# A change to a kernel

A Trainium2 kernel in raw Bass. Each change is traced through the code before it is run; then its result is given, and at the end why.

## The inputs

The reference program's inputs, by name, type and shape:

~~~text
x: float32 [4, 512, 512]
ctx_1024: float32 [4, 512, 256]
L0_attn_Wq: float32 [512, 2048]
L0_attn_bq: float32 [2048]
L0_attn_Wk: float32 [512, 128]
L0_attn_bk: float32 [128]
L0_attn_Wv: float32 [512, 128]
L0_attn_bv: float32 [128]
L0_attn_Wo: float32 [2048, 512]
L0_attn_bo: float32 [512]
L0_xattn_Wq: float32 [128, 256]
L0_xattn_bq: float32 [128]
L0_xattn_Wk: float32 [128, 256]
L0_xattn_bk: float32 [128]
L0_ffn_gate_W_packed: int32 [4096, 256]
L0_ffn_gate_scales: float32 [4096, 16]
L0_ffn_up_W_packed: int32 [4096, 256]
L0_ffn_up_scales: float32 [4096, 16]
L0_ffn_down_W_packed: int32 [512, 2048]
L0_ffn_down_scales: float32 [512, 128]
~~~

## The kernel

This version passes the check below. Parts that the changes do not touch are left out, as marked.

~~~python
from contextlib import ExitStack
import numpy as np
import concourse.bass as bass
from concourse import mybir
F32 = mybir.dt.float32
F32R = mybir.dt.float32r
I32 = mybir.dt.int32
ACT = mybir.ActivationFunctionType
ALU = mybir.AluOpType
AX = mybir.AxisListType
P = 128
EPS = 1e-5
def decoder_layer(nc, x_in, ctx_in, wq_in, bq_in, wk_in, bk_in, wv_in, bv_in, wo_in, bo_in, xwq_in, xbq_in, xwk_in,
                  xbk_in, gate_in, gate_s_in, up_in, up_s_in, down_in, down_s_in, out):
    B, S, D = x_in.shape
    C = ctx_in.shape[2]
    HD = wk_in.shape[1]
    H = wq_in.shape[1] // HD
    F = gate_in.shape[0]
    NT = S // P
# ... lines 21 to 24 left out
    TILES = (H + 1) * NT
    XH = H
    LN1, CTX, KEY, VAL, XQ, XK, LN2 = 0, 4, 6, 7, 8, 9, 10
    ITEMS = 14
    LAST = H + 3
    LOOP0, LOOP1 = 4, H - 2
    NG = 256
    NCH = NG // P
    G = F // NG
    STEPS = G * B
    UNITS = 3 * NCH
# ... lines 36 to 39 left out
    def tiles_before(b, h, j=0):
        return b * TILES + h * NT + j
    ctx = ExitStack()
    with ctx:
# ... lines 44 to 74 left out
        h_ready = sem("h_ready")
        bo_added = sem("bo_added")
        held = sem("held")
        item_mm = sem("item_mm")
        item_pre = sem("item_pre")
        item_hi = sem("item_hi")
        item_lo = sem("item_lo")
        wq_hi_made = sem("wq_hi_made")
        wq_lo_made = sem("wq_lo_made")
        wo_hi_made = sem("wo_hi_made")
        wo_lo_made = sem("wo_lo_made")
        q_mm = sem("q_mm")
        q_hi_made = sem("q_hi_made")
        q_lo_made = sem("q_lo_made")
        s_mm = sem("s_mm")
        max_made = sem("max_made")
        exp_made = sem("exp_made")
        rsum_inv = sem("rsum_inv")
        p_normed = sem("p_normed")
        t_mm = sem("t_mm")
        pt_hi_made = sem("pt_hi_made")
        pt_lo_made = sem("pt_lo_made")
        pv_mm = sem("pv_mm")
        at_hi_made = sem("at_hi_made")
        at_lo_made = sem("at_lo_made")
        wo_mm = sem("wo_mm")
        acc_ready = sem("acc_ready")
        att_added = sem("att_added")
        xm_mm = sem("xm_mm")
        xm_added = sem("xm_added")
        scales_times4 = sem("scales_times4")
        dq_shift = sem("dq_shift")
# ... lines 107 to 109 left out
        dq_sum = sem("dq_sum")
        dq_value = sem("dq_value")
        dq_weight = sem("dq_weight")
        w_mm = sem("w_mm")
        w_hi_made = sem("w_hi_made")
        w_lo_made = sem("w_lo_made")
# ... lines 116 to 120 left out
        v_made = sem("v_made")
        in_hi_made = sem("in_hi_made")
        in_lo_made = sem("in_lo_made")
        down_mm = sem("down_mm")
        down_added = sem("down_added")
        stored = sem("stored")
        def mm3(pe, bank, w, m, start, stop):
# ... lines 128 to 133 stand in the diff
            return ap.bitcast(F32)
        def layer_norm_stats(dve, n, xt):
            for t in range(NT):
                dve.bn_stats(stats[:, t, :], xt(t)).then_inc(ln_bn, 1)
            dve.wait_ge(ln_bn, n * NT + NT)
# ... lines 139 to 141 left out
        def layer_norm_scale(dve, n, xt):
            dve.wait_ge(ln_rstd, n + 1)
            for t in range(NT):
                dve.tensor_scalar(hn[:, t, :], xt(t), mv[:, t, 0:1], rstd[:, t:t + 1], ALU.subtract,
                                  ALU.mult).then_inc(h_ready, 1)
# ... lines 147 to 152 left out
        with ExitStack() as att:
# ... lines 154 to 188 left out
            wq_dram = wq_in.rearrange("(c p) (h d) -> p c h d", p=P, d=HD)
            wo_dram = wo_in.rearrange("(h d) n -> d h n", d=HD)
            ctx_dram = ctx_in.rearrange("b (t p) c -> b p t c", p=P)
            x_dram = x_in.rearrange("b (t p) n -> b p t n", p=P)
            SMALL_LOADS = 11
# ... lines 194 to 200 stand in the diff
                with engine.Fori(0, (LOOP1 - LOOP0) // 2) as n:
                    for par in range(2):
                        iteration(b, n * 2 + (LOOP0 + par), par)
                for i in range(LOOP1, last + 1):
                    iteration(b, i, i % 2)
            blk = att.enter_context(nc.Block())
            @blk.sync
            def _(sp):
                for b in range(B):
                    sp.dma_start(x[:, b * NT:(b + 1) * NT, :], x_dram[b]).then_inc(x_loaded, 16)
                    if b == 0:
                        with nc.allow_non_contiguous_dma(reason="biases as columns, once"):
# ... lines 213 to 219 left out
                                (bv[:], bv_in.partition_broadcast(P)),
                                (bo[:], bo_in.partition_broadcast(P)),
                            ):
                                sp.dma_start(dst, src).then_inc(small_loaded, 16)
                            sp.dma_start(bq[:, 0:H // 2], bq_in.rearrange("(h d) -> d h", d=HD)[:, 0:H // 2])\
                              .then_inc(small_loaded, 16)
                            sp.dma_start(bq[:, H // 2:H], bq_in.rearrange("(h d) -> d h", d=HD)[:, H // 2:H])\
# ... lines 227 to 243 stand in the diff
                                   pattern=[[-1, P]], channel_multiplier=1).then_inc(const_made, 1)
                pool.memset(neg_half[:], -0.5).then_inc(const_made, 1)
                pool.wait_ge(const_made, 3)
                def iteration(b, i, par):
# ... lines 248 to 260 stand in the diff
                    layer_norm_rstd(pool, b * 2)
# ... lines 262 to 274 stand in the diff
                    for c in range(CC):
                        mm = pe.transpose(ps_v[:, (n * CC + c) * P:(n * CC + c + 1) * P],
                                          xw[:, n, c * P:(c + 1) * P], ident[:])
                mm.then_inc(once_mm, 1)
                pe.wait_ge(once_lo, 3)
                def transposed_tile(bank, t):
                    for c in range(KC):
                        mm = pe.transpose(bank[:, c * P:(c + 1) * P], hn[:, t, c * P:(c + 1) * P], ident[:])
                    mm.then_inc(item_mm, 1)
                def iteration(b, i, par):
# ... lines 285 to 292 stand in the diff
                            mm.then_inc(t_mm, 1)
# ... lines 294 to 309 stand in the diff
                            if j == KC - 1:
                                mm.then_inc(q_mm, 1)
                        if at_work(i, 1, H + 1):
# ... lines 313 to 328 stand in the diff
                            if last:
                                mm.then_inc(acc_ready, 1)
                            elif j == NT - 1:
                                mm.then_inc(wo_mm, 1)
                    if isinstance(i, int) and i - 4 == H - 1:
# ... lines 334 to 352 stand in the diff
                    mm.then_inc(item_mm, 1)
                    for t in range(NT):
                        for c in range(KC):
                            mm = mm3(pe, ps_v[:, t * P:(t + 1) * P],
# ... lines 357 to 363 stand in the diff
                                     (ctxT[0][:, c, :], ctxT[1][:, c, :]), c == 0, c == CC - 1)
# ... lines 365 to 379 stand in the diff
                                     (hT[0][:, c, t * P:(t + 1) * P], hT[1][:, c, t * P:(t + 1) * P]),
                                     (pT[XH % 2][0][:, c, :], pT[XH % 2][1][:, c, :]), c == 0, c == KC - 1)
# ... lines 382 to 451 stand in the diff
                        tile_hi(b, LN2, t)
            @blk.vector
            def _(dve):
# ... lines 455 to 463 stand in the diff
                dve.wait_ge(once_hi, 2)
                dve.tensor_tensor(xwT[1][:].rearrange("p a c d -> p (a c d)"), ps_v[:],
# ... lines 466 to 472 stand in the diff
                       .then_inc(p_normed, 1)
                def iteration(b, i, par):
                    for j in range(NT):
                        if j == 0 and at_work(i, 2, H + 1):
                            normalise(b, i - 2, par, NT - 1)
                        if j > 0 and at_work(i, 1, H + 1):
# ... lines 479 to 529 stand in the diff
                    dve.wait_ge(bo_added, b * NT + NT)
                    for t in range(NT):
                        dve.wait_ge(acc_ready, b * NT + t + 1)
                        dve.tensor_tensor(x[:, b * NT + t, :], acc[t][:], x[:, b * NT + t, :], ALU.add)\
                           .then_inc(att_added, 1)
                    dve.wait_ge(att_added, b * NT + NT)
                    hold(dve)
                    layer_norm_stats(dve, b * 2 + 1, x_tile(b))
                    layer_norm_scale(dve, b * 2 + 1, x_tile(b))
# ... lines 539 to 545 stand in the diff
            def sb(name, shape, dt=F32):
                return ffn.enter_context(nc.sbuf_tensor(name, shape, dt))
            def pair(name, shape):
                return sb(name + "_hi", shape, F32R), sb(name + "_lo", shape, F32R)
            h3T = pair("h3T", [P, KC, B * S])
            wg = [pair(f"wg{n}", [P, NCH, KC, P]) for n in range(2)]
            wu = [pair(f"wu{n}", [P, NCH, KC, P]) for n in range(2)]
            wd = [pair(f"wd{n}", [P, NCH, D]) for n in range(2)]
            inter = [pair(f"inter{n}", [P, NCH, S]) for n in range(2)]
            act_buf = [sb(f"act_buf{n}", [P, S]) for n in range(NCH)]
# ... lines 556 to 568 left out
            gate_dram = gate_in.rearrange("(g n p) k -> p g n k", p=P, n=NCH)
            up_dram = up_in.rearrange("(g n p) k -> p g n k", p=P, n=NCH)
# ... lines 571 to 574 left out
            def unit_index(g, n):
                return g * UNITS + n
            @blk.sync
            def _(sp):
                with nc.allow_non_contiguous_dma(reason="scales"):
                    sp.dma_start(gate_s[:], gate_s_in.rearrange("(n p) k -> p n k", p=P)).then_inc(scales_loaded, 16)
# ... lines 581 to 587 stand in the diff
                      .then_inc(packed_loaded[0], 16)
                    sp.dma_start(packed[:, 2, :].rearrange("p (t k) -> p t k", t=KC), down_dram[:, g])\
                      .then_inc(packed_loaded[1], 16)
                for b in range(B):
                    sp.wait_ge(down_added, 2 + (G - 1) * B * NT + (b + 1) * NT)
                    sp.dma_start(out_dram[b], x[:, b * NT:(b + 1) * NT, :]).then_inc(stored, 16)
                sp.wait_ge(stored, 16 * B)
            def substeps(emit, engine):
                with engine.Fori(0, G // 2 - 1) as n:
# ... lines 597 to 601 left out
            def _(pool):
                with pool.Fori(0, B) as b:
                    layer_norm_rstd(pool, b + 2 * B)
                pool.wait_ge(scales_times4, 3)
                def unit(g, n, k):
# ... lines 607 to 614 stand in the diff
                        ins = pool.tensor_tensor(dq_w[:, r, :].rearrange("p (k e) -> p k e", e=BLK),
                                                 dq_c[:, r, :].rearrange("p (k e) -> p k e", e=BLK), sc, ALU.mult)
                    else:
                        j = k - 2 * NCH
                        sc = down_s[:, :, bass.ds(g * (NG // BLK) + j * (P // BLK), P // BLK)]\
# ... lines 620 to 623 left out
                    ins.then_inc(dq_weight, 1)
# ... lines 625 to 627 left out
                    if not last_group:
                        for k in UNITS_AT[b]:
                            unit(g + 1, ORDER.index(k), k)
                substeps(emit, pool)
            @blk.tensor
# ... lines 633 to 656 stand in the diff
                                     (h3T[0][:, c, b * S:(b + 1) * S], h3T[1][:, c, b * S:(b + 1) * S]),
                                     c == 0, c == KC - 1)
                        mm.then_inc(gu_mm, 1)
# ... lines 660 to 668 stand in the diff
                        mm = mm3(pe, bank_d[t % 2][:], (i[0][:, n, t * P:(t + 1) * P], i[1][:, n, t * P:(t + 1) * P]),
                                 (wd[gp][0][:, n, :], wd[gp][1][:, n, :]), n == 0, n == NCH - 1)
# ... lines 671 to 677 stand in the diff
                    nb = (b + 1) % B
                    ng, ngp = (g, gp) if nb else (g + 1, 1 - gp)
                    more = nb or not last_group
                    if more:
                        gate_up(ng, ngp, nb, 0)
# ... lines 683 to 692 left out
            def weight_place(k, gp):
                pairs = (wg, wg, wu, wu, wd, wd)[k][gp]
                if k < 2 * NCH:
                    return [w[:, k % NCH].rearrange("p c n -> p (c n)") for w in pairs]
                return [w[:, k - 2 * NCH, :] for w in pairs]
            @blk.scalar
            def _(act):
                act.wait_ge(scales_loaded, 48)
                for s in (gate_s, up_s, down_s):
# ... lines 702 to 732 stand in the diff
                    unit_hi(0, n, k, 0)
                for n in range(NCH):
                    elementwise(0, 0, n)
                def emit(g, gp, b, last_group):
                    nb = (b + 1) % B
# ... lines 738 to 740 left out
                    for n in range(NCH):
# ... lines 742 to 745 left out
                    for n in units:
                        unit_hi(g + 1, n, ORDER[n], 1 - gp)
                substeps(emit, act)
            @blk.vector
            def _(dve):
# ... lines 751 to 760 stand in the diff
                           .then_inc(item_lo, 1)
                def unit_codes(g, n, k):
                    u, r = unit_index(g, n), n % 2
                    if k < 2 * NCH:
                        src = packed[:, k // NCH, (k % NCH) * 256:(k % NCH) * 256 + 256]
                        dst = dq_f[:, r, :].bitcast(I32).rearrange("p (k e) -> p k e", e=2)
                        dve.wait_ge(packed_loaded[0], g * 32 + 32)
                        parts = [(dst[:, :, e], src) for e in range(2)]
                    else:
                        j = k - 2 * NCH
                        src = packed[:, 2, :].rearrange("p (t k) -> p t k", t=KC)[:, :, j * 64:(j + 1) * 64]
# ... lines 772 to 794 stand in the diff
                    u, r = unit_index(g, n), n % 2
                    dve.wait_ge(w_hi_made, u + 1)
                    hi, lo = weight_place(k, gp)
                    dve.tensor_tensor(lo, bank_w[r][:], f32(hi), ALU.subtract).then_inc(w_lo_made, 1)
                def elementwise_z(g, b, n):
                    e = (g * B + b) * NCH + n
# ... lines 801 to 803 left out
                def elementwise_v(g, b, n):
                    e = (g * B + b) * NCH + n
# ... lines 806 to 809 left out
                    dve.scalar_tensor_tensor(out=act_buf[n][:], in0=act_buf[n][:], scalar=0.5, in1=bank_u[n][:],
                                             op0=ALU.mult, op1=ALU.mult).then_inc(v_made, 1)
                def elementwise_lo(g, b, n):
                    e = (g * B + b) * NCH + n
                    dve.wait_ge(in_hi_made, e + 1)
                    i = inter[b % 2]
                    dve.tensor_tensor(i[1][:, n, :], act_buf[n][:], f32(i[0][:, n, :]), ALU.subtract)\
# ... lines 817 to 823 stand in the diff
                    unit_codes(0, n, k)
                    unit_clamp(0, n)
                    unit_value(0, n)
                    unit_lo(0, n, k, 0)
                for n in range(NCH):
# ... lines 829 to 831 left out
                def emit(g, gp, b, last_group):
# ... lines 833 to 836 left out
                    for n in range(NCH):
# ... lines 838 to 873 left out
~~~

## The check

Each version is built for the chip and then run in the instruction-level simulator with its race detector on. The run must end, and the outputs must be finite and agree with the reference within bounds. A version can fail by a data race, a semaphore race, a deadlock, NaN or inf, wrong values, a read of memory that it has not written, or a refusal by the build. The simulator fills memory that was never written with NaN and refuses most reads of bytes that still belong to an earlier tile.

## Change 1, to the kernel above

~~~diff
--- before.py
+++ after.py
@@ -128,6 +128,17 @@
             pe.matmul(bank, w[0], m[0], start=start, stop=False, skip_group_check=True)
             pe.matmul(bank, w[0], m[1], start=False, stop=False, skip_group_check=True)
             return pe.matmul(bank, w[1], m[0], start=False, stop=stop, skip_group_check=True)
+        START = 1
+        pe_started = (item_mm, xm_mm, pv_mm, wo_mm, s_mm, t_mm, q_mm, w_mm, down_mm)
+        act_started = (item_hi, wq_hi_made, wo_hi_made, q_hi_made, at_hi_made, pt_hi_made, exp_made)
+        dve_started = (item_lo, item_pre, xm_added, q_lo_made, at_lo_made, pt_lo_made, max_made, p_normed, dq_shift,
+                       dq_value, w_lo_made, v_made, in_lo_made, h_ready)
+        pool_started = (wq_lo_made, wo_lo_made, dq_sum, dq_weight)
+        def start(engine, sems):
+            for s in sems:
+                engine.sem_inc(s, START)
+        def at_least_0(n):
+            return max(n, 0) if isinstance(n, int) else n
         def hold(engine):
             engine.sem_inc(held, 1)
         def f32(ap):
@@ -194,7 +205,7 @@
             def at_work(i, lag, n):
                 return not isinstance(i, int) or 0 <= i - lag < n
             def before(b, per, h, less):
-                return b * per + (max(h - less, 0) if isinstance(h, int) else h - less)
+                return b * per + at_least_0(h - less)
             def pipeline(engine, b, iteration, first, last):
                 for i in range(first, LOOP0):
                     iteration(b, i, i % 2)
@@ -227,17 +238,18 @@
                               .then_inc(small_loaded, 16)
                 def iteration(b, i, par):
                     if at_work(i, -2, H):
-                        sp.wait_ge(wq_lo_made, before(b, H, i + 2, 1))
+                        sp.wait_ge(wq_lo_made, START + before(b, H, i + 2, 1))
                         sp.dma_start(wq_st[:, par], wq_dram[:, :, i + 2, :]).then_inc(wq_loaded[par], 16)
                     if at_work(i, 1, H):
-                        sp.wait_ge(wo_lo_made, before(b, H, i - 1, 1))
+                        sp.wait_ge(wo_lo_made, START + before(b, H, i - 1, 1))
                         sp.dma_start(wo_st[:, 1 - par], wo_dram[:, i - 1, :]).then_inc(wo_loaded[1 - par], 16)
                 with sp.Fori(0, B) as b:
-                    sp.wait_ge(item_mm, b * ITEMS)
+                    sp.wait_ge(item_mm, START + b * ITEMS)
                     sp.dma_start(ctx_sb[:], ctx_dram[b]).then_inc(ctx_loaded, 16)
                     pipeline(sp, b, iteration, -2, H)
             @blk.gpsimd
             def _(pool):
+                start(pool, pool_started)
                 pool.memset(ident[:], 0.0).then_inc(const_made, 1)
                 pool.wait_ge(const_made, 1)
                 pool.affine_select(out=ident[:], in_=ident[:], compare_op=ALU.not_equal, fill=1.0, base=0,
@@ -248,13 +260,13 @@
                     if at_work(i, -1, H):
                         h = i + 1
                         w = wq[1 - par]
-                        pool.wait_ge(wq_hi_made, b * H + h + 1)
+                        pool.wait_ge(wq_hi_made, START + b * H + h + 1)
                         pool.tensor_tensor(w[1][:], wq_st[:, 1 - par], f32(w[0][:]), ALU.subtract)\
                             .then_inc(wq_lo_made, 1)
                     if at_work(i, 3, H):
                         h = i - 3
                         w = wo[1 - par]
-                        pool.wait_ge(wo_hi_made, b * H + h + 1)
+                        pool.wait_ge(wo_hi_made, START + b * H + h + 1)
                         pool.tensor_tensor(w[1][:], wo_st[:, 1 - par], f32(w[0][:]), ALU.subtract)\
                             .then_inc(wo_lo_made, 1)
                 with pool.Fori(0, B) as b:
@@ -262,13 +274,14 @@
                     for t in range(NT):
                         if t == 0:
                             pool.wait_ge(small_loaded, 16 * SMALL_LOADS)
-                        pool.wait_ge(h_ready, b * 2 * NT + t + 1)
+                        pool.wait_ge(h_ready, START + b * 2 * NT + t + 1)
                         pool.tensor_tensor(x[:, b * NT + t, :], x[:, b * NT + t, :], bo[:], ALU.add)\
                             .then_inc(bo_added, 1)
                     pipeline(pool, b, iteration, -1, LAST)
                     layer_norm_rstd(pool, b * 2 + 1)
             @blk.tensor
             def _(pe):
+                start(pe, pe_started)
                 pe.wait_ge(const_made, 3)
                 pe.wait_ge(small_loaded, 16 * SMALL_LOADS)
                 for n in range(2):
@@ -285,8 +298,8 @@
                     for j in range(NT):
                         if at_work(i, 2, H + 1):
                             h, p = i - 2, par
-                            pe.wait_ge(p_normed, tiles_before(b, h, j + 1))
-                            pe.wait_ge(pt_lo_made, tiles_before(b, h, j))
+                            pe.wait_ge(p_normed, START + tiles_before(b, h, j + 1))
+                            pe.wait_ge(pt_lo_made, START + tiles_before(b, h, j))
                             for c in range(NT):
                                 mm = pe.transpose(ps_t[:, c * P:(c + 1) * P], prob[:, p, j, c * P:(c + 1) * P],
                                                   ident[:])
@@ -294,16 +307,16 @@
                         if at_work(i, 3, H):
                             h, p = i - 3, 1 - par
                             if j == 0:
-                                pe.wait_ge(pt_lo_made, tiles_before(b, h, NT))
-                                pe.wait_ge(at_lo_made, b * H + h)
+                                pe.wait_ge(pt_lo_made, START + tiles_before(b, h, NT))
+                                pe.wait_ge(at_lo_made, START + b * H + h)
                             mm = mm3(pe, ps_v[:], (v[0][:, j, :], v[1][:, j, :]),
                                      (pT[p][0][:, j, :], pT[p][1][:, j, :]), j == 0, j == NT - 1)
                             if j == NT - 1:
                                 mm.then_inc(pv_mm, 1)
                         if at_work(i, 0, H):
                             if j == 0:
-                                pe.wait_ge(wq_lo_made, b * H + i + 1)
-                                pe.wait_ge(q_lo_made, b * H + i)
+                                pe.wait_ge(wq_lo_made, START + b * H + i + 1)
+                                pe.wait_ge(q_lo_made, START + b * H + i)
                             w = wq[par]
                             mm = mm3(pe, ps_q[:], (w[0][:, j, :], w[1][:, j, :]), (hT[0][:, j, :], hT[1][:, j, :]),
                                      j == 0, j == KC - 1)
@@ -313,16 +326,16 @@
                             h, p = i - 1, 1 - par
                             cross = isinstance(i, int) and h == XH
                             if j == 0 and not cross:
-                                pe.wait_ge(q_lo_made, b * H + h + 1)
-                            pe.wait_ge(exp_made, tiles_before(b, h, j))
+                                pe.wait_ge(q_lo_made, START + b * H + h + 1)
+                            pe.wait_ge(exp_made, START + tiles_before(b, h, j))
                             qq, kk = (xq, xk) if cross else (q[p], kT)
                             mm3(pe, ps_s[:], (qq[0][:, j * P:(j + 1) * P], qq[1][:, j * P:(j + 1) * P]),
                                 (kk[0][:], kk[1][:]), True, True).then_inc(s_mm, 1)
                         if at_work(i, 4, H):
                             h, p = i - 4, par
                             if j == 0:
-                                pe.wait_ge(wo_lo_made, b * H + h + 1)
-                                pe.wait_ge(at_lo_made, b * H + h + 1)
+                                pe.wait_ge(wo_lo_made, START + b * H + h + 1)
+                                pe.wait_ge(at_lo_made, START + b * H + h + 1)
                             last = isinstance(i, int) and h == H - 1
                             mm = mm3(pe, acc[j][:], (at[p][0][:, j * P:(j + 1) * P], at[p][1][:, j * P:(j + 1) * P]),
                                      (wo[p][0][:], wo[p][1][:]), False, last)
@@ -334,19 +347,19 @@
                         pe.matmul(ps_v[:], zeros[:, 0:P], zeros[:], start=True, stop=True,
                                   skip_group_check=True).then_inc(wo_mm, 1)
                 with pe.Fori(0, B) as b:
-                    pe.wait_ge(item_lo, b * ITEMS)
-                    for t in range(NT):
-                        pe.wait_ge(h_ready, b * 2 * NT + t + 1)
+                    pe.wait_ge(item_lo, START + b * ITEMS)
+                    for t in range(NT):
+                        pe.wait_ge(h_ready, START + b * 2 * NT + t + 1)
                         transposed_tile(acc[t], t)
                     pe.wait_ge(ctx_loaded, b * 16 + 16)
-                    pe.wait_ge(xm_added, b * NT)
+                    pe.wait_ge(xm_added, START + b * NT)
                     for n, bank in enumerate((ps_s, ps_t)):
                         for m in range(2):
                             for c in range(CC):
                                 mm = pe.transpose(bank[:, (m * CC + c) * P:(m * CC + c + 1) * P],
                                                   ctx_sb[:, 2 * n + m, c * P:(c + 1) * P], ident[:])
                         mm.then_inc(item_mm, 1)
-                    pe.wait_ge(item_lo, b * ITEMS + LN1 + NT)
+                    pe.wait_ge(item_lo, START + b * ITEMS + LN1 + NT)
                     for c in range(KC):
                         mm = mm3(pe, ps_q[:], (wkv_p[0][:, 0, c, :], wkv_p[1][:, 0, c, :]),
                                  (hT[0][:, c, :], hT[1][:, c, :]), c == 0, c == KC - 1)
@@ -357,7 +370,7 @@
                                      (hT[0][:, c, t * P:(t + 1) * P], hT[1][:, c, t * P:(t + 1) * P]),
                                      (wkv_p[0][:, 1, c, :], wkv_p[1][:, 1, c, :]), c == 0, c == KC - 1)
                     mm.then_inc(item_mm, 1)
-                    pe.wait_ge(item_lo, b * ITEMS + CTX + 2)
+                    pe.wait_ge(item_lo, START + b * ITEMS + CTX + 2)
                     for n, bank in enumerate((ps_s, ps_t)):
                         for c in range(CC):
                             mm = mm3(pe, bank[:], (xwT[0][:, n, c, :], xwT[1][:, n, c, :]),
@@ -365,15 +378,15 @@
                         mm.then_inc(item_mm, 1)
                     for t in range(NT):
                         pe.matmul(acc[t][:], zeros[:, 0:P], zeros[:], start=True, stop=False, skip_group_check=True)
-                    pe.wait_ge(item_lo, b * ITEMS + XK + 1)
+                    pe.wait_ge(item_lo, START + b * ITEMS + XK + 1)
                     pipeline(pe, b, iteration, 0, LAST)
                     for t in range(NT):
-                        pe.wait_ge(h_ready, (b * 2 + 1) * NT + t + 1)
+                        pe.wait_ge(h_ready, START + (b * 2 + 1) * NT + t + 1)
                         transposed_tile(acc[t], t)
-                    pe.wait_ge(pt_lo_made, tiles_before(b + 1, 0))
-                    pe.wait_ge(q_lo_made, b * H + H)
-                    pe.wait_ge(at_lo_made, b * H + H)
-                    pe.wait_ge(item_lo, b * ITEMS + ITEMS)
+                    pe.wait_ge(pt_lo_made, START + tiles_before(b + 1, 0))
+                    pe.wait_ge(q_lo_made, START + b * H + H)
+                    pe.wait_ge(at_lo_made, START + b * H + H)
+                    pe.wait_ge(item_lo, START + b * ITEMS + ITEMS)
                     for t in range(NT):
                         for c in range(KC):
                             mm = mm3(pe, xm_bank[t][:],
@@ -382,70 +395,70 @@
                         mm.then_inc(xm_mm, 1)
             @blk.scalar
             def _(act):
+                start(act, act_started)
                 act.wait_ge(small_loaded, 16 * SMALL_LOADS)
                 act.activation(wkv_p[0][:], wkv[:], ACT.Copy).then_inc(once_hi, 1)
                 act.wait_ge(once_mm, 1)
                 act.activation(xwT[0][:].rearrange("p a c d -> p (a c d)"), ps_v[:], ACT.Copy).then_inc(once_hi, 1)
                 def tile_hi(b, n, t):
-                    act.wait_ge(item_mm, b * ITEMS + n + t + 1)
+                    act.wait_ge(item_mm, START + b * ITEMS + n + t + 1)
                     act.activation(hT[0][:, :, t * P:(t + 1) * P], acc[t][:].rearrange("p (c n) -> p c n", c=KC),
                                    ACT.Copy).then_inc(item_hi, 1)
                 def iteration(b, i, par):
                     for j in range(NT):
                         if at_work(i, 2, H + 1):
                             h, p = i - 2, par
-                            act.wait_ge(t_mm, tiles_before(b, h, j + 1))
+                            act.wait_ge(t_mm, START + tiles_before(b, h, j + 1))
                             if j == 0:
-                                act.wait_ge(pv_mm, before(b, H, h, 1))
+                                act.wait_ge(pv_mm, START + before(b, H, h, 1))
                                 if isinstance(h, int) and h == 0:
-                                    act.wait_ge(xm_mm, b * NT)
+                                    act.wait_ge(xm_mm, START + b * NT)
                             act.activation(pT[p][0][:, :, j * P:(j + 1) * P],
                                            ps_t[:].rearrange("p (c n) -> p c n", c=NT), ACT.Copy)\
                                .then_inc(pt_hi_made, 1)
                         if j == NT - 1 and at_work(i, 3, H):
                             h, p = i - 3, 1 - par
-                            act.wait_ge(pv_mm, b * H + h + 1)
-                            act.wait_ge(wo_mm, before(b, H, h, 1))
+                            act.wait_ge(pv_mm, START + b * H + h + 1)
+                            act.wait_ge(wo_mm, START + before(b, H, h, 1))
                             act.activation(at[p][0][:], ps_v[:], ACT.Copy).then_inc(at_hi_made, 1)
                         if j == NT - 1 and at_work(i, 0, H):
-                            act.wait_ge(q_mm, b * H + i + 1)
-                            act.wait_ge(s_mm, b * TILES + (max(i - 1, 0) if isinstance(i, int) else i - 1) * NT)
+                            act.wait_ge(q_mm, START + b * H + i + 1)
+                            act.wait_ge(s_mm, START + b * TILES + at_least_0(i - 1) * NT)
                             act.activation(q[par][0][:], ps_q[:], ACT.Identity, bias=bq[:, bass.ds(i, 1)])\
                                .then_inc(q_hi_made, 1)
                         if at_work(i, 1, H + 1):
                             h, p = i - 1, 1 - par
-                            act.wait_ge(max_made, tiles_before(b, h, j + 1))
-                            act.wait_ge(t_mm, before(b, TILES, (h - 2) * NT + j + 1, 0) if not isinstance(h, int)
-                                        else b * TILES + (0 if h < 2 else (h - 2) * NT + j + 1))
+                            act.wait_ge(max_made, START + tiles_before(b, h, j + 1))
+                            act.wait_ge(t_mm, START + b * TILES + (0 if isinstance(h, int) and h < 2 else (h - 2) * NT + j + 1))
                             act.activation(prob[:, p, j, :], ps_s[:], ACT.Exp, bias=neg_max[:, p, j:j + 1],
                                            accum_out=rsum[:, p, j:j + 1]).then_inc(exp_made, 1)
                         if j == 0 and at_work(i, -1, H):
                             h, p = i + 1, 1 - par
                             wait_loaded(wq_loaded[p], b, h, p)
-                            act.wait_ge(q_mm, before(b, H, h, 1))
+                            act.wait_ge(q_mm, START + before(b, H, h, 1))
                             act.activation(wq[p][0][:], wq_st[:, p], ACT.Copy).then_inc(wq_hi_made, 1)
                         if j == 1 and at_work(i, 3, H):
                             h, p = i - 3, 1 - par
                             wait_loaded(wo_loaded[p], b, h, p)
-                            act.wait_ge(wo_mm, before(b, H, h, 1))
+                            act.wait_ge(wo_mm, START + before(b, H, h, 1))
                             act.activation(wo[p][0][:], wo_st[:, p], ACT.Copy).then_inc(wo_hi_made, 1)
                 def wait_loaded(loaded, b, h, p):
                     act.wait_ge(loaded, b * (8 * H) + h * 8 + (16 - 8 * p))
                 with act.Fori(0, B) as b:
-                    act.wait_ge(xm_mm, b * NT)
+                    act.wait_ge(xm_mm, START + b * NT)
                     for t in range(NT):
                         tile_hi(b, LN1, t)
                     for n, bank in enumerate((ps_s, ps_t)):
-                        act.wait_ge(item_mm, b * ITEMS + CTX + n + 1)
+                        act.wait_ge(item_mm, START + b * ITEMS + CTX + n + 1)
                         act.activation(ctxT[0][:, :, 2 * n * P:(2 * n + 2) * P].rearrange("p c (m n) -> p m c n", m=2),
                                        bank[:].rearrange("p (m c n) -> p m c n", m=2, c=CC), ACT.Copy)\
                            .then_inc(item_hi, 1)
-                    act.wait_ge(item_pre, b * 2 + 1)
+                    act.wait_ge(item_pre, START + b * 2 + 1)
                     act.activation(kT[0][:], kf[:], ACT.Copy).then_inc(item_hi, 1)
-                    act.wait_ge(item_pre, b * 2 + 2)
+                    act.wait_ge(item_pre, START + b * 2 + 2)
                     act.activation(v[0][:], vf[:], ACT.Copy).then_inc(item_hi, 1)
                     for n, (bank, dst, bias) in enumerate(((ps_s, xq, xbq), (ps_t, xk, xbk))):
-                        act.wait_ge(item_mm, b * ITEMS + XQ + n + 1)
+                        act.wait_ge(item_mm, START + b * ITEMS + XQ + n + 1)
                         act.activation(dst[0][:], bank[:], ACT.Identity, bias=bias[:]).then_inc(item_hi, 1)
                     pipeline(act, b, iteration, -1, LAST)
                     for t in range(NT):
@@ -455,9 +468,10 @@
                 def x_tile(b):
                     return lambda t: x[:, b * NT + t, :]
                 def tile_lo(b, n, t):
-                    dve.wait_ge(item_hi, b * ITEMS + n + t + 1)
+                    dve.wait_ge(item_hi, START + b * ITEMS + n + t + 1)
                     dve.tensor_tensor(hT[1][:, :, t * P:(t + 1) * P], acc[t][:].rearrange("p (c n) -> p c n", c=KC),
                                       f32(hT[0][:, :, t * P:(t + 1) * P]), ALU.subtract).then_inc(item_lo, 1)
+                start(dve, dve_started)
                 dve.memset(f32(zeros[:]), 0.0).then_inc(once_lo, 1)
                 dve.wait_ge(once_hi, 1)
                 dve.tensor_tensor(wkv_p[1][:], wkv[:], f32(wkv_p[0][:]), ALU.subtract).then_inc(once_lo, 1)
@@ -466,7 +480,7 @@
                                   f32(xwT[0][:].rearrange("p a c d -> p (a c d)")), ALU.subtract).then_inc(once_lo, 1)
                 dve.wait_ge(x_loaded, 16 * B)
                 def normalise(b, h, p, j):
-                    dve.wait_ge(exp_made, tiles_before(b, h, j + 1))
+                    dve.wait_ge(exp_made, START + tiles_before(b, h, j + 1))
                     dve.reciprocal(rinv[:, p, j:j + 1], rsum[:, p, j:j + 1]).then_inc(rsum_inv, 1)
                     dve.wait_ge(rsum_inv, tiles_before(b, h, j + 1))
                     dve.tensor_scalar(prob[:, p, j, :], prob[:, p, j, :], rinv[:, p, j:j + 1], None, ALU.mult)\
@@ -479,51 +493,51 @@
                             normalise(b, i - 1, 1 - par, j - 1)
                         if at_work(i, 2, H + 1):
                             h, p = i - 2, par
-                            dve.wait_ge(pt_hi_made, tiles_before(b, h, j + 1))
+                            dve.wait_ge(pt_hi_made, START + tiles_before(b, h, j + 1))
                             dve.tensor_tensor(pT[p][1][:, :, j * P:(j + 1) * P],
                                               ps_t[:].rearrange("p (c n) -> p c n", c=NT),
                                               f32(pT[p][0][:, :, j * P:(j + 1) * P]), ALU.subtract)\
                                .then_inc(pt_lo_made, 1)
                         if j == NT - 1 and at_work(i, 3, H):
                             h, p = i - 3, 1 - par
-                            dve.wait_ge(at_hi_made, b * H + h + 1)
+                            dve.wait_ge(at_hi_made, START + b * H + h + 1)
                             dve.tensor_tensor(at[p][1][:], ps_v[:], f32(at[p][0][:]), ALU.subtract)\
                                .then_inc(at_lo_made, 1)
                         if at_work(i, 1, H + 1):
                             h, p = i - 1, 1 - par
-                            dve.wait_ge(s_mm, tiles_before(b, h, j + 1))
+                            dve.wait_ge(s_mm, START + tiles_before(b, h, j + 1))
                             dve.tensor_reduce(neg_max[:, p, j:j + 1], ps_s[:], AX.X, ALU.max, negate=True)\
                                .then_inc(max_made, 1)
                         if j == NT - 1 and at_work(i, 0, H):
-                            dve.wait_ge(q_hi_made, b * H + i + 1)
+                            dve.wait_ge(q_hi_made, START + b * H + i + 1)
                             dve.scalar_tensor_tensor(out=q[par][1][:], in0=ps_q[:], scalar=bq[:, bass.ds(i, 1)],
                                                      in1=f32(q[par][0][:]), op0=ALU.add, op1=ALU.subtract)\
                                .then_inc(q_lo_made, 1)
                 with dve.Fori(0, B) as b:
                     layer_norm_stats(dve, b * 2, x_tile(b))
-                    dve.wait_ge(item_mm, b * ITEMS)
+                    dve.wait_ge(item_mm, START + b * ITEMS)
                     layer_norm_scale(dve, b * 2, x_tile(b))
                     for t in range(NT):
                         tile_lo(b, LN1, t)
                     for n, bank in enumerate((ps_s, ps_t)):
-                        dve.wait_ge(item_hi, b * ITEMS + CTX + n + 1)
+                        dve.wait_ge(item_hi, START + b * ITEMS + CTX + n + 1)
                         for m in range(2):
                             ins = dve.tensor_tensor(
                                 ctxT[1][:, :, (2 * n + m) * P:(2 * n + m + 1) * P],
                                 bank[:, m * CC * P:(m + 1) * CC * P].rearrange("p (c n) -> p c n", c=CC),
                                 f32(ctxT[0][:, :, (2 * n + m) * P:(2 * n + m + 1) * P]), ALU.subtract)
                         ins.then_inc(item_lo, 1)
-                    dve.wait_ge(item_mm, b * ITEMS + KEY + 1)
+                    dve.wait_ge(item_mm, START + b * ITEMS + KEY + 1)
                     dve.tensor_scalar(kf[:], ps_q[:], bk[:], SCALE, ALU.add, ALU.mult).then_inc(item_pre, 1)
-                    dve.wait_ge(item_mm, b * ITEMS + VAL + 1)
+                    dve.wait_ge(item_mm, START + b * ITEMS + VAL + 1)
                     for t in range(NT):
                         ins = dve.tensor_tensor(vf[:, t, :], ps_v[:, t * P:(t + 1) * P], bv[:], ALU.add)
                     ins.then_inc(item_pre, 1)
                     for n, (f, dst) in enumerate(((kf, kT), (vf, v))):
-                        dve.wait_ge(item_hi, b * ITEMS + KEY + n + 1)
+                        dve.wait_ge(item_hi, START + b * ITEMS + KEY + n + 1)
                         dve.tensor_tensor(dst[1][:], f[:], f32(dst[0][:]), ALU.subtract).then_inc(item_lo, 1)
                     for n, (bank, dst, bias) in enumerate(((ps_s, xq, xbq), (ps_t, xk, xbk))):
-                        dve.wait_ge(item_hi, b * ITEMS + XQ + n + 1)
+                        dve.wait_ge(item_hi, START + b * ITEMS + XQ + n + 1)
                         dve.scalar_tensor_tensor(out=dst[1][:], in0=bank[:], scalar=bias[:], in1=f32(dst[0][:]),
                                                  op0=ALU.add, op1=ALU.subtract).then_inc(item_lo, 1)
                     pipeline(dve, b, iteration, 0, LAST)
@@ -539,7 +553,7 @@
                     for t in range(NT):
                         tile_lo(b, LN2, t)
                     for t in range(NT):
-                        dve.wait_ge(xm_mm, b * NT + t + 1)
+                        dve.wait_ge(xm_mm, START + b * NT + t + 1)
                         dve.tensor_tensor(x[:, b * NT + t, :], xm_bank[t][:], x[:, b * NT + t, :], ALU.add)\
                            .then_inc(xm_added, 1)
         with ExitStack() as ffn:
@@ -581,7 +595,7 @@
                     sp.dma_start(up_s[:], up_s_in.rearrange("(n p) k -> p n k", p=P)).then_inc(scales_loaded, 16)
                     sp.dma_start(down_s[:], down_s_in.rearrange("(t p) k -> p t k", p=P)).then_inc(scales_loaded, 16)
                 with sp.Fori(0, G) as g:
-                    sp.wait_ge(dq_shift, g * (2 * UNITS))
+                    sp.wait_ge(dq_shift, START + g * (2 * UNITS))
                     sp.dma_start(packed[:, 0, :].rearrange("p (n k) -> p n k", n=NCH), gate_dram[:, g])\
                       .then_inc(packed_loaded[0], 16)
                     sp.dma_start(packed[:, 1, :].rearrange("p (n k) -> p n k", n=NCH), up_dram[:, g])\
@@ -607,8 +621,8 @@
                     u, r = unit_index(g, n), n % 2
                     pool.wait_ge(dq_clamp, u + 1)
                     pool.tensor_tensor(dq_g[:, r, :], dq_g[:, r, :], dq_f[:, r, :], ALU.add).then_inc(dq_sum, 1)
-                    pool.wait_ge(dq_value, u + 1)
-                    pool.wait_ge(w_mm, u - 1 if not isinstance(u, int) else max(u - 1, 0))
+                    pool.wait_ge(dq_value, START + u + 1)
+                    pool.wait_ge(w_mm, START + at_least_0(u - 1))
                     if k < 2 * NCH:
                         sc = (gate_s, up_s)[k // NCH][:, bass.ds(g * NCH + k % NCH, 1), :]\
                             .rearrange("p a k -> p (a k)").unsqueeze(2).to_broadcast([P, D // BLK, BLK])
@@ -633,24 +647,23 @@
             def _(pe):
                 with pe.Fori(0, B) as b:
                     for t in range(NT):
-                        pe.wait_ge(h_ready, (b + 2 * B) * NT + t + 1)
-                        pe.wait_ge(item_lo, B * ITEMS + b * NT)
+                        pe.wait_ge(h_ready, START + (b + 2 * B) * NT + t + 1)
+                        pe.wait_ge(item_lo, START + B * ITEMS + b * NT)
                         for c in range(KC):
                             mm = pe.transpose(acc[t][:, c * P:(c + 1) * P], hn[:, t, c * P:(c + 1) * P], ident[:])
                         mm.then_inc(item_mm, 1)
                 def unit(g, n):
                     u, r = unit_index(g, n), n % 2
-                    pe.wait_ge(dq_weight, u + 1)
-                    pe.wait_ge(w_lo_made, u - 1 if not isinstance(u, int) else max(u - 1, 0))
+                    pe.wait_ge(dq_weight, START + u + 1)
+                    pe.wait_ge(w_lo_made, START + at_least_0(u - 1))
                     for c in range(KC):
                         mm = pe.transpose(bank_w[r][:, c * P:(c + 1) * P], dq_w[:, r, c * P:(c + 1) * P], ident[:])
                     mm.then_inc(w_mm, 1)
                 def gate_up(g, gp, b, n):
                     s = g * B + b
                     if b == 0:
-                        pe.wait_ge(w_lo_made, unit_index(g, 2 * (n + 1)))
-                    pe.wait_ge(v_made, (s - 1) * NCH + n + 1 if not isinstance(s, int)
-                               else max((s - 1) * NCH + n + 1, 0))
+                        pe.wait_ge(w_lo_made, START + unit_index(g, 2 * (n + 1)))
+                    pe.wait_ge(v_made, START + at_least_0((s - 1) * NCH + n + 1))
                     for w, bank in ((wg[gp], bank_g[n]), (wu[gp], bank_u[n])):
                         for c in range(KC):
                             mm = mm3(pe, bank[:], (w[0][:, n, c, :], w[1][:, n, c, :]),
@@ -660,9 +673,9 @@
                 def down(g, gp, b, t):
                     s = g * B + b
                     if t == 0:
-                        pe.wait_ge(in_lo_made, s * NCH + NCH)
+                        pe.wait_ge(in_lo_made, START + s * NCH + NCH)
                         if b == 0:
-                            pe.wait_ge(w_lo_made, unit_index(g, UNITS))
+                            pe.wait_ge(w_lo_made, START + unit_index(g, UNITS))
                     pe.wait_ge(down_added, s * NT + t + 1)
                     i = inter[b % 2]
                     for n in range(NCH):
@@ -671,7 +684,7 @@
                     mm.then_inc(down_mm, 1)
                 for n in range(UNITS):
                     unit(0, n)
-                pe.wait_ge(item_lo, B * ITEMS + B * NT)
+                pe.wait_ge(item_lo, START + B * ITEMS + B * NT)
                 for n in range(NCH):
                     gate_up(0, 0, 0, n)
                 def emit(g, gp, b, last_group):
@@ -702,31 +715,30 @@
                     act.activation(s[:], s[:], ACT.Copy, scale=4.0).then_inc(scales_times4, 1)
                 with act.Fori(0, B) as b:
                     for t in range(NT):
-                        act.wait_ge(item_mm, B * ITEMS + b * NT + t + 1)
+                        act.wait_ge(item_mm, START + B * ITEMS + b * NT + t + 1)
                         act.activation(h3T[0][:, :, bass.ds(b * S + t * P, P)],
                                        acc[t][:].rearrange("p (c n) -> p c n", c=KC), ACT.Copy).then_inc(item_hi, 1)
                 def unit_sign(g, n):
                     u, r = unit_index(g, n), n % 2
                     act.wait_ge(dq_bits, u + 1)
-                    act.wait_ge(dq_value, u - 1 if not isinstance(u, int) else max(u - 1, 0))
+                    act.wait_ge(dq_value, START + at_least_0(u - 1))
                     act.activation(dq_c[:, r, :], dq_f[:, r, :], ACT.Sign).then_inc(dq_sign, 1)
                 def unit_hi(g, n, k, gp):
                     u, r = unit_index(g, n), n % 2
-                    act.wait_ge(w_mm, u + 1)
+                    act.wait_ge(w_mm, START + u + 1)
                     if n == 0 and not (isinstance(g, int) and g == 0):
-                        act.wait_ge(down_mm, (g - 1) * (B * NT))
+                        act.wait_ge(down_mm, START + (g - 1) * (B * NT))
                     act.activation(weight_place(k, gp)[0], bank_w[r][:], ACT.Copy).then_inc(w_hi_made, 1)
                 def elementwise(g, b, n):
                     e = (g * B + b) * NCH + n
                     act.wait_ge(gu_mm, e * 2 + 2)
-                    act.wait_ge(in_lo_made, e - 1 if not isinstance(e, int) else max(e - 1, 0))
+                    act.wait_ge(in_lo_made, START + at_least_0(e - 1))
                     act.activation(act_buf[n][:], bank_g[n][:], ACT.Square).then_inc(sq_made, 1)
                     act.wait_ge(z_made, e + 1)
                     act.activation(act_buf[n][:], act_buf[n][:], ACT.Tanh, scale=GELU_A * GELU_B).then_inc(tanh_made, 1)
-                    act.wait_ge(v_made, e + 1)
+                    act.wait_ge(v_made, START + e + 1)
                     if n == 0:
-                        act.wait_ge(down_mm, (g * B + b - 1) * NT if not isinstance(g, int)
-                                    else max((g * B + b - 1) * NT, 0))
+                        act.wait_ge(down_mm, START + at_least_0((g * B + b - 1) * NT))
                     act.activation(inter[b % 2][0][:, n, :], act_buf[n][:], ACT.Copy).then_inc(in_hi_made, 1)
                 for n, k in enumerate(ORDER):
                     unit_sign(0, n)
@@ -751,10 +763,10 @@
                 dve.sem_inc(down_added, 2)
                 with dve.Fori(0, B) as b:
                     layer_norm_stats(dve, b + 2 * B, lambda t: x[:, b * NT + t, :])
-                    dve.wait_ge(item_mm, B * ITEMS + b * NT)
+                    dve.wait_ge(item_mm, START + B * ITEMS + b * NT)
                     layer_norm_scale(dve, b + 2 * B, lambda t: x[:, b * NT + t, :])
                     for t in range(NT):
-                        dve.wait_ge(item_hi, B * ITEMS + b * NT + t + 1)
+                        dve.wait_ge(item_hi, START + B * ITEMS + b * NT + t + 1)
                         dve.tensor_tensor(h3T[1][:, :, bass.ds(b * S + t * P, P)],
                                           acc[t][:].rearrange("p (c n) -> p c n", c=KC),
                                           f32(h3T[0][:, :, bass.ds(b * S + t * P, P)]), ALU.subtract)\
@@ -772,23 +784,23 @@
                         dst = dq_f[:, r, :].bitcast(I32).rearrange("p (t k e) -> p t k e", t=KC, e=2)
                         dve.wait_ge(packed_loaded[1], g * 16 + 16)
                         parts = [(dst[:, :, :, e], src) for e in range(2)]
-                    dve.wait_ge(dq_sum, u - 1 if not isinstance(u, int) else max(u - 1, 0))
+                    dve.wait_ge(dq_sum, START + at_least_0(u - 1))
                     for e, (d, s) in enumerate(parts):
                         dve.tensor_scalar(d, s, 28 - 4 * e, 6, ALU.logical_shift_left, ALU.arith_shift_right)\
                            .then_inc(dq_shift, 1)
-                    dve.wait_ge(dq_shift, u * 2 + 2)
+                    dve.wait_ge(dq_shift, START + u * 2 + 2)
                     f = dq_f[:, r, :].bitcast(I32)
                     dve.tensor_scalar(f, f, CODE_MASK, CODE_EXP, ALU.bitwise_and, ALU.bitwise_or).then_inc(dq_bits, 1)
                 def unit_clamp(g, n):
                     u, r = unit_index(g, n), n % 2
                     dve.wait_ge(dq_bits, u + 1)
-                    dve.wait_ge(dq_value, u - 1 if not isinstance(u, int) else max(u - 1, 0))
+                    dve.wait_ge(dq_value, START + at_least_0(u - 1))
                     dve.tensor_scalar(dq_g[:, r, :], dq_f[:, r, :], -0.25, 0.25, ALU.max, ALU.min).then_inc(dq_clamp, 1)
                 def unit_value(g, n):
                     u, r = unit_index(g, n), n % 2
-                    dve.wait_ge(dq_sum, u + 1)
+                    dve.wait_ge(dq_sum, START + u + 1)
                     dve.wait_ge(dq_sign, u + 1)
-                    dve.wait_ge(dq_weight, u - 1 if not isinstance(u, int) else max(u - 1, 0))
+                    dve.wait_ge(dq_weight, START + at_least_0(u - 1))
                     dve.scalar_tensor_tensor(out=dq_c[:, r, :], in0=dq_c[:, r, :], scalar=-0.25, in1=dq_g[:, r, :],
                                              op0=ALU.mult, op1=ALU.add).then_inc(dq_value, 1)
                 def unit_lo(g, n, k, gp):
@@ -817,7 +829,7 @@
                        .then_inc(in_lo_made, 1)
                 def add_down(g, b, t):
                     s = g * B + b
-                    dve.wait_ge(down_mm, s * NT + t + 1)
+                    dve.wait_ge(down_mm, START + s * NT + t + 1)
                     xt = x[:, b * NT + t, :]
                     dve.tensor_tensor(xt, bank_d[t % 2][:], xt, ALU.add).then_inc(down_added, 1)
                 for n, k in enumerate(ORDER):
~~~

### Trace

**Step 1. Inventory, in diff order.**
- Helpers: `START = 1`, four tuples of semaphores, `start(engine, sems)`, `at_least_0`. `before` now uses `at_least_0`.
- sync, attention: waits on `wq_lo_made`, `wo_lo_made`, `item_mm` gain `START`.
- gpsimd, attention: `start(pool, pool_started)`; waits on `wq_hi_made`, `wo_hi_made`, `h_ready` shift.
- tensor, attention: `start(pe, pe_started)`; waits on `p_normed`, `pt_lo_made`, `at_lo_made`, `wq_lo_made`, `q_lo_made`, `exp_made`, `wo_lo_made`, `item_lo`, `h_ready`, `xm_added` shift.
- scalar, attention: `start(act, act_started)`; waits on `item_mm`, `t_mm`, `pv_mm`, `xm_mm`, `wo_mm`, `q_mm`, `s_mm`, `max_made`, `item_pre` shift; the `t_mm` expression is rewritten.
- vector, attention: `start(dve, dve_started)`; waits on `item_hi`, `exp_made`, `pt_hi_made`, `at_hi_made`, `s_mm`, `q_hi_made`, `item_mm`, `xm_mm` shift.
- FFN, all engines: waits on `dq_shift`, `dq_value`, `w_mm`, `h_ready`, `item_lo`, `dq_weight`, `w_lo_made`, `v_made`, `in_lo_made`, `item_mm`, `down_mm`, `item_hi`, `dq_sum` shift; inline `max(...)` forms become `at_least_0`.
- No buffer, bank, shape or data operand changes.

**Step 2. Does each raised semaphore have one owner, and is that owner the engine that starts it?**
PE: `item_mm` from `transposed_tile` and the projections, `xm_mm`, `pv_mm`, `wo_mm` (including the zero matmul at `i - 4 == H - 1`), `s_mm`, `t_mm`, `q_mm`, `w_mm`, `down_mm`. All sit on `pe.` instructions.
ACT: `item_hi`, `wq_hi_made`, `wo_hi_made`, `q_hi_made`, `at_hi_made`, `pt_hi_made`, `exp_made`. All sit on `act.activation`.
DVE: `item_lo`, `item_pre`, `xm_added`, the `_lo_made` subtractions, `max_made`, `p_normed`, `dq_shift`, `dq_value`, `w_lo_made`, `v_made`, `in_lo_made`, and `h_ready` from `layer_norm_scale(dve, ...)`.
Pool: `wq_lo_made`, `wo_lo_made`, `dq_sum`, `dq_weight`, all on `pool.tensor_tensor`.
No printed increment of these comes from a second engine, so the extra 1 adds no second incrementing engine.

**Step 3. Can the extra 1 arrive after a counted increment, so that a wait is met by a different mix?**
`start` runs `engine.sem_inc(s, START)` before the first instruction in each printed body: before `pool.memset(ident[:], ...)`, before PE's first `wait_ge`, before ACT's first `wait_ge`, and in DVE after two `def`s and before `dve.memset(f32(zeros[:]), 0.0)`. The Trainium skill (PSUM page) says a semaphore op executes on the sequencer itself, while engine instructions are dispatched from it. The danger it names is such an increment overtaking earlier engine work. Here no earlier engine work exists in the block, and every counted increment belongs to an instruction the same sequencer dispatches later. The count is therefore 1 before it can be 2. The unchanged `dve.sem_inc(down_added, 2)` followed by DVE tensor increments has the same structure.

**Step 4. Is any wait on a raised semaphore left unshifted?** Such a wait would release one event early and race. Going through the waits that stay unshifted in print: `const_made`, `small_loaded`, `once_mm`, `once_hi`, `once_lo`, `ctx_loaded`, `x_loaded`, `wq_loaded` and `wo_loaded` (through `wait_loaded`), `ln_bn`, `ln_rstd`, `bo_added`, `acc_ready`, `att_added`, `rsum_inv`, `dq_clamp`, `dq_bits`, `dq_sign`, `w_hi_made`, `in_hi_made`, `gu_mm`, `z_made`, `down_added`, `packed_loaded`, `scales_loaded`, `scales_times4`, `stored`. None is in a tuple. Two look alike and deserve care: `dve.wait_ge(w_hi_made, u + 1)` and `dve.wait_ge(in_hi_made, e + 1)`. `act_started` ends at `exp_made` and holds neither, so 1 still means the first ACT copy. `normalise` waits `rsum_inv` unshifted, and `rsum_inv` is not raised either.
The bodies of `layer_norm_rstd`, parts of `elementwise_z`/`elementwise_v`, and some of the `emit` functions are left out; whether they wait on a raised semaphore cannot be read.

**Step 5. The opposite fault: a shifted wait on an unraised semaphore, which would hang at its last count.** Taking each shifted name against the tuples: every name listed in step 1 appears in one. Last trips: `pe.wait_ge(item_lo, START + b * ITEMS + ITEMS)` at b = B−1 needs 1 + 14B. DVE posts per b 4 (LN1) + 2 (ctx) + 2 (K,V) + 2 (XQ,XK) + 4 (LN2) = 14 with NT = 4, plus 1 from start. Equal. `dve.wait_ge(item_mm, START + b * ITEMS + VAL + 1)` at b = 0 needs 9: start 1, tiles 4, ctx 2, key 1, value 1 = 9.
For `dq_shift`, sync waits `START + g * (2 * UNITS)`: at g = 1 with `UNITS` = 6 that is 13, and six units post two each, plus 1. Exact.

**Step 6. Zero thresholds that now wait for 1.** `sp.wait_ge(wq_lo_made, START + 0)` on the first trip, `pe.wait_ge(at_lo_made, START)`, `act.wait_ge(xm_mm, START)` and `dve.wait_ge(item_mm, START)` were immediate and now need another engine's start. Could these form a cycle? Every start precedes all waits printed in its own block body and waits on nothing, and sync owns no raised semaphore. No cycle arises.

**Step 7. Rewritten clamps.** `s_mm`: `at_least_0(i - 1) * NT` equals the old form: i = 0 gives 0, i = 5 gives 16, symbolic i gives `(i - 1) * NT`.
`t_mm`: h = 1 gives 0; h = 2, j = 0 gives 1; symbolic h gives `(h - 2) * NT + j + 1`, and the old call `before(..., 0)` gave exactly that. The conditional is parenthesised, so `START + b * TILES` stays in both arms.
`v_made`: s = 0, n = 0 gives max(−1, 0) = 0; at s = 1, n = 1 the value is 2.
`down_mm` in `elementwise`: the old test was on `g`, the new one on the whole value. The printed prologue passes integer `g` and `b`; a symbolic `g` makes the value symbolic, giving the same unclamped expression. `unit_hi` is called with `g + 1` in `emit`, so its `(g - 1) * (B * NT)` is 0 or more.

**Step 8. Names and build.** `mm3` has a parameter called `start`; it is local to `mm3` and its matmuls use that, while the block bodies call the outer function. `start=True` elsewhere is a keyword. Every member of the tuples is created above `mm3`, and `at_least_0` is defined before `before`. An integer plus a loop expression already occurred in `B * ITEMS + b * NT`. `sem_inc` takes no memory operand, so no operand rule applies. Semaphore count is unchanged.

**Step 9. Weighing.** The change adds a constant to both sides of each printed count and turns trivial waits into waits on an early start. No disagreement was found. The riskiest wait is DVE's `w_hi_made` beside the shifted `w_lo_made`; `act_started`, which omits `w_hi_made`, closes it. The remaining doubt is an unshifted wait in left-out lines. The forecast is a pass.

Verdict before the run: it passes the check (chance of passing: 91 in 100).

### Result

The version passed the check.

## Why change 1 passed

A near version failed with a semaphore race:

~~~text
SemaphoreRace: Pool (I-6620) waits for semaphore $118 h_ready >= 2, which can be met by SP (I-100) (incremented it to 1), DVE (I-2235) (incremented it to 2) and also by DVE (I-2235) (incremented it to 2), DVE (I-2236) (incremented it to 3), DVE (I-2237) (incremented it to 4), DVE (I-2238) (incremented it to 5): on hardware the wait may pass after either.
~~~

From that version to this one (the hunks that bear on the fault; 3 others are left out):

~~~diff
--- before.py
+++ after.py
@@ -130,9 +130,12 @@
             return pe.matmul(bank, w[1], m[0], start=False, stop=stop, skip_group_check=True)
         START = 1
-        started = (item_mm, item_hi, item_lo, item_pre, xm_added, xm_mm, wq_hi_made, wq_lo_made,
-                   wo_hi_made, wo_lo_made, q_lo_made, q_hi_made, at_lo_made, at_hi_made, pt_lo_made, pt_hi_made,
-                   exp_made, pv_mm, wo_mm, s_mm, t_mm, q_mm, max_made, p_normed,
-                   dq_shift, dq_value, dq_sum, dq_weight, w_mm, w_lo_made, v_made, in_lo_made,
-                   down_mm, h_ready)
+        pe_started = (item_mm, xm_mm, pv_mm, wo_mm, s_mm, t_mm, q_mm, w_mm, down_mm)
+        act_started = (item_hi, wq_hi_made, wo_hi_made, q_hi_made, at_hi_made, pt_hi_made, exp_made)
+        dve_started = (item_lo, item_pre, xm_added, q_lo_made, at_lo_made, pt_lo_made, max_made, p_normed, dq_shift,
+                       dq_value, w_lo_made, v_made, in_lo_made, h_ready)
+        pool_started = (wq_lo_made, wo_lo_made, dq_sum, dq_weight)
+        def start(engine, sems):
+            for s in sems:
+                engine.sem_inc(s, START)
         def at_least_0(n):
             return max(n, 0) if isinstance(n, int) else n
@@ -234,6 +237,4 @@
                             sp.dma_start(bq[:, H // 2:H], bq_in.rearrange("(h d) -> d h", d=HD)[:, H // 2:H])\
                               .then_inc(small_loaded, 16)
-                for s in started:
-                    sp.sem_inc(s, START)
                 def iteration(b, i, par):
                     if at_work(i, -2, H):
@@ -468,4 +472,5 @@
                     dve.tensor_tensor(hT[1][:, :, t * P:(t + 1) * P], acc[t][:].rearrange("p (c n) -> p c n", c=KC),
                                       f32(hT[0][:, :, t * P:(t + 1) * P]), ALU.subtract).then_inc(item_lo, 1)
+                start(dve, dve_started)
                 dve.memset(f32(zeros[:]), 0.0).then_inc(once_lo, 1)
                 dve.wait_ge(once_hi, 1)
~~~

The riskiest place is who adds the extra 1. Thresholds such as `pool.wait_ge(h_ready, START + b * 2 * NT + t + 1)` assume that 1 is already counted. At b = 0, t = 0 the wait needs 2: the start plus the first `layer_norm_scale` increment.

In this version `start(dve, dve_started)` posts it. DVE makes every other printed `h_ready` increment too, and the call stands before `dve.memset(f32(zeros[:]), 0.0)`. One engine's program order therefore puts 1 before 2, and the wait has one meaning.

In the near version `for s in started: sp.sem_inc(s, START)` ran on SP, and no printed wait puts its `h_ready` increment, the last in `started`, ahead of DVE's. The message shows just this: `h_ready >= 2` met by SP (to 1) with DVE I-2235 (to 2), or by a set naming I-2235 to I-2238. The two sets hold different increments.

The rule comes from the message: a wait that different sets of increments can meet is refused. The PSUM page adds that semaphore ops execute on the sequencer and do not wait for engine work to complete; here no printed engine work of the same engine precedes the start.

By the count, a late SP start could only delay that wait, not release it early (not run). The harm on a chip is therefore not shown.

The trace in hindsight. The forecast was right. Steps 2 and 3 decided it: one incrementing engine per raised semaphore, and a start ahead of every counted increment. The recount agrees: `item_lo` 4 + 2 + 2 + 2 + 4 = 14 per b, `item_mm` 9 at `VAL`, `dq_shift` 13 at g = 1. Step 9 named `w_hi_made` beside `w_lo_made` as riskiest; the near run points instead to which engine posts the 1, a point steps 2 and 3 had closed. Step 4 left open waits in unprinted lines, `layer_norm_rstd` among them; the pass settles in the simulator that none of them fails the check.

To carry over. When a change offsets semaphore counts with an initial increment, check that the engine posting it is the one that makes all later increments of that semaphore, and that it posts before them, or that waits order its post before them; an unordered second engine lets a wait be met by different increments.
